# Channel attention, differential attention and mixture-of-experts feed-forward over sixteen images

A Trainium2 kernel in raw Bass, and a series of changes to it. Each change is traced through the code, then its result is given.

Each of the `B` = 16 batches passes through a channel-attention stage, eight heads of differential attention with group normalisation, and a shared expert plus eight routed experts. The tensor queue writes matmuls into the eight banks of `ps`; the scalar queue does the exponentials, square roots and tanh; the vector queue does reductions, residual additions and the low parts of the splits into high and low parts. The sync queue loads `xin`, builds `stack`, its maximum rows included, by DMA, and stores `res` into `out`. The sync, scalar, vector and tensor queues loop over the batches on their own, and counting semaphores order them: within a batch, each threshold is the batch index times the increments per batch, plus the position within the batch. The `stage` buffer is reused under several views, and within the vector queue `link` waits on `step` where one instruction needs the one before.

## The inputs

The reference program's inputs, by name, type and shape:

~~~text
x: float32 [16, 256, 32, 32]
L0_conv_Wq: float32 [32, 256]
L0_conv_bq: float32 [32]
L0_conv_Wk: float32 [32, 256]
L0_conv_bk: float32 [32]
L0_conv_Wv: float32 [32, 256]
L0_conv_bv: float32 [32]
L0_conv_Wo: float32 [256, 32]
L0_conv_bo: float32 [256]
L0_conv_gamma: float32 [1]
L1_attn_K1_w: float32 [256, 256]
L1_attn_K1_b: float32 [256]
L1_attn_Q1_w: float32 [256, 256]
L1_attn_K2_w: float32 [256, 256]
L1_attn_K2_b: float32 [256]
L1_attn_Q2_w: float32 [256, 256]
L1_attn_V_w: float32 [256, 256]
L1_attn_lambda_q1: float32 [8, 1]
L1_attn_lambda_k1: float32 [8, 1]
L1_attn_lambda_q2: float32 [8, 1]
L1_attn_lambda_k2: float32 [8, 1]
L1_attn_gn_w: float32 [256]
L1_attn_gn_b: float32 [256]
L1_attn_out_w: float32 [256, 256]
L1_attn_out_b: float32 [256]
L1_ffn_router: float32 [256, 8]
L1_ffn_shared_gate: float32 [256, 128]
L1_ffn_shared_up: float32 [256, 128]
L1_ffn_shared_down: float32 [128, 256]
L1_ffn_W_gate: float32 [8, 256, 128]
L1_ffn_W_up: float32 [8, 256, 128]
L1_ffn_W_down: float32 [8, 128, 256]
~~~

## The kernel

This version passes the check below.

~~~python
from contextlib import ExitStack
import numpy as np
import concourse.bass as bass
from concourse import mybir
F32 = mybir.dt.float32
F32R = mybir.dt.float32r
ACT = mybir.ActivationFunctionType
ALU = mybir.AluOpType
AX = mybir.AxisListType
P = 128
B, C, N = 16, 256, 1024
CT = C // P
NT = N // P
HALF = 512
NH = N // HALF
CR = 32
NJ = N // CR // 4
HEADS, HD = 8, 32
UNITS = 2 * HEADS
SCALE = float(HD) ** -0.5
E, HID = 8, 128
NE = E + 1
CQ = 256
AUX = 96
KS = AUX + 2
NST, NP = 3, 3
LN_EPS = 1e-5
W_QK = 0
W_V = W_QK + 4 * CT * C
W_O = W_V + CT * C
W_GU = W_O + CT * C
W_R = W_GU + NE * 2 * CT * HID
W_SEL = W_R + CT * E
W_SPLIT = W_SEL + E * P
F_QKV = 0
F_DOWN = F_QKV + CT * 3 * CR
F_WO = F_DOWN + NE * C
F_ID = F_WO + C
F_BLK = F_ID + P
F_IDX = F_BLK + P
F_VEC = F_IDX + NT * E
(V_BK, V_BV, V_BO, V_GAM, V_K1B, V_K2B, V_GNW, V_GNB, V_OUTB, V_LAM, V_BQ) = (
    0, 1, 2, 4, 5, 7, 9, 11, 13, 15, 47)
F_ALL = F_VEC + V_BQ + CR
FRONT = (2, 1, 2, 1, 2, 0, 0, 0)
T_AT = 6
PROJ_STEP = UNITS // 2 - 2
def ring_order():
    order = [("proj", t) for t in range(4)]
    order += [("score", 0, q) for q in range(NT)] + [("turn", 0)]
    for u in range(UNITS):
        if u == PROJ_STEP:
            order += [("proj", 4 + t) for t in range(4)]
        q = 0
        for kt in range(NT):
            if u + 1 < UNITS:
                order += [("score", u + 1, q + i) for i in range(FRONT[kt])]
                q += FRONT[kt]
                if kt == T_AT:
                    order.append(("turn", u + 1))
    return order
RING = ring_order()
RING_AT = {item: n for n, item in enumerate(RING)}
SLOT_USES = [len(range(s, UNITS, NST)) for s in range(NST)]
STACK_DMAS, AUX_DMAS = 5, 2
DVE_STEPS = 125
def build(nc, x, w_split, w_full, out):
    ctx = ExitStack()
    with ctx:
        def sb(name, shape, dt=F32):
            return ctx.enter_context(nc.sbuf_tensor(name, shape, dt))
        def sem(name):
            return ctx.enter_context(nc.semaphore(name))
        wh = sb("w_hi", [P, W_SPLIT], F32R)
        wl = sb("w_lo", [P, W_SEL], F32R)
        wf = sb("w_full", [P, F_ALL])
        ones = sb("ones", [P, CR])
        gbo = sb("gamma_bo", [P, CT])
        nlam = sb("minus_lambda", [P, HEADS])
        xin = sb("x_tile", [P, CT, N])
        res = sb("residual", [P, CT, N])
        xh = sb("act_hi", [P, CT, N], F32R)
        xl = sb("act_lo", [P, CT, N], F32R)
        stage = sb("stage", [P, 2, 4, N])
        stack = sb("stack", [P, NST, 2, N], F32R)
        probs = sb("probs", [P, NP, N])
        vt = sb("v_tokens", [P, NT, C])
        ocm = sb("o_channels", [P, CT, N])
        oh = sb("o_head", [P, 2, CQ])
        rec = sb("recip_sum", [P, CQ])
        ot = sb("o_second", [P, CQ])
        comb_t = sb("combine_rows", [P, N], F32R)
        nm = sb("minus_max", [P, 2, NT])
        mrow = sb("max_rows", [NT, 2, 2, P], F32R)
        small = sb("small", [P, 160])
        route = sb("route", [P, 6, NT * E])
        flat = stage[:, :, :, :].rearrange("p a t n -> p (a t n)")
        xt = flat[:, 0:NT * C].rearrange("p (t c) -> p t c", t=NT)
        qt_sb = flat[:, 2048:2048 + NJ * CR].rearrange("p (j c) -> p j c", j=NJ)
        k4_sb = flat[:, 2304:2304 + NJ * CR].rearrange("p (j c) -> p j c", j=NJ)
        a2_sb = flat[0:CR, 2560:2560 + C]
        at_sb = flat[0:CR, 2816:2816 + 5 * CR].rearrange("p (a c) -> p a c", a=5)
        v_sb = flat[0:CR, 3072:3072 + N]
        on_sb = flat[:, 0:CT * N].rearrange("p (t n) -> p t n", t=CT)
        th = flat[:, 0:2 * HALF].rearrange("p (s n) -> p s n", s=2)
        hid = flat[:, 1024:1024 + 2 * HALF].rearrange("p (s n) -> p s n", s=2)
        gu = flat[:, 2048:2048 + HALF]
        guu = flat[:, 2560:2560 + HALF]
        ps = ctx.enter_context(nc.psum_tensor("psum", [P, 8, HALF], F32))
        def wide(slot):
            return ps[:, 2 * slot:2 * slot + 2, :]
        def ident():
            return wf[:, F_ID:F_ID + P]
        def vec(c, n=1, rows=P):
            return wf[0:rows, F_VEC + c:F_VEC + c + n]
        raw_in, full_in, setup = sem("raw_weights_in"), sem("full_weights_in"), sem("setup_done")
        setup_step = sem("setup_step")
        sel_in, filled = sem("selectors_in"), sem("constants_filled")
        x_in, x_used, y_out = sem("x_in"), sem("x_used"), sem("y_out")
        step = sem("dve_step")
        c_full, c_ready, c_max, c_exp = sem("conv_filled"), sem("conv_ready"), sem("conv_max"), sem("conv_exp")
        t_full, t_var, t_sd, t_rs = sem("tokens_filled"), sem("ln_var"), sem("ln_sd"), sem("ln_rstd")
        n_act, n_dve = sem("ln_normed_act"), sem("ln_normed_dve")
        back_full, back_hi, back_lo = sem("back_filled"), sem("back_hi"), sem("back_lo")
        v_full, v_ready = sem("v_filled"), sem("v_ready")
        ring_full, ring_free = sem("ring_filled"), sem("ring_free")
        proj_hi = sem("proj_hi")
        stack_in = [sem(f"stack_in{s}") for s in range(NST)]
        aux_in = [sem(f"aux_in{s}") for s in range(NST)]
        st_full, p_ready, pv_done = sem("st_filled"), sem("probs_ready"), sem("pv_done")
        o_free, oh_ready = sem("o_free"), sem("o_head_ready")
        o_in = [sem(f"o_in{s}") for s in range(2)]
        g_stat, g_full, g_var, g_sd = sem("gn_stat"), sem("gn_filled"), sem("gn_var"), sem("gn_sd")
        on_ready, on_hi, on_lo = sem("on_ready"), sem("on_hi"), sem("on_lo")
        y1_full, y1_ready = sem("y1_filled"), sem("y1_ready")
        r_full, r_z, r_exp, r_comb = sem("router_filled"), sem("router_z"), sem("router_exp"), sem("combine_ready")
        cb_full, cb_hi, cb_lo = sem("combine_filled"), sem("combine_hi"), sem("combine_lo")
        f_full, f_th, f_hid, f_down, f_out = (
            sem("ffn_filled"), sem("ffn_tanh"), sem("ffn_hidden"), sem("ffn_down"), sem("ffn_out"))
        block = ctx.enter_context(nc.Block())
        @block.sync
        def _(sp):
            sp.dma_start(wf[:, :], w_full).then_inc(full_in, 16)
            sp.dma_start(flat[:, 0:W_SEL], w_split[:, 0:W_SEL]).then_inc(raw_in, 16)
            sp.dma_start(res[:, 0, :], w_split[:, W_SEL:W_SPLIT]).then_inc(sel_in, 16)
            sp.dma_start(xin[:, :, :], x[0].rearrange("(t p) n -> p t n", p=P)).then_inc(x_in, 16)
            def batch(b, more):
                def load_stack(u):
                    if u % 8 == 0:
                        sp.wait_ge(ring_free, b * len(RING) + RING_AT["proj", 4 * (u // 8) + 3] + 1)
                    elif u >= NST:
                        sp.wait_ge(pv_done, b * UNITS * NT + (u - NST + 1) * NT)
                    s, rows, m = u % NST, slice(HD * (u // 2 % 4), HD * (u // 2 % 4) + HD), u % 2
                    st = stack[:, s, :, :].bitcast(F32)
                    parts = ((st[0:HD, :, :], stage[rows, 0, 2 * m:2 * m + 2, :]),
                             (st[HD:2 * HD, 0, :], stage[rows, 1, 2 * m, :]),
                             (st[HD:2 * HD, 1, :], stage[rows, 0, 2 * m + 1, :]),
                             (st[2 * HD:3 * HD, 0, :], stage[rows, 0, 2 * m, :]),
                             (st[2 * HD:3 * HD, 1, :], stage[rows, 1, 2 * m + 1, :]))
                    for dst, src in parts:
                        sp.dma_start(dst, src).then_inc(stack_in[s], 16)
                def load_aux(u):
                    sp.wait_ge(ring_free, b * len(RING) + RING_AT["turn", u] + 1)
                    for part in range(2):
                        sp.dma_start(stack[AUX + part:AUX + part + 1, u % NST, 0, :].bitcast(F32)
                                     .rearrange("p (t n) -> p t n", t=NT),
                                     mrow[:, u % 2, part, :].bitcast(F32)).then_inc(aux_in[u % NST], 16)
                def save_head(h):
                    sp.wait_ge(oh_ready, b * HEADS + h + 1)
                    for c in range(4):
                        sp.dma_start(ocm[HD * (h % 4):HD * (h % 4) + HD, h // 4, c * CQ:(c + 1) * CQ],
                                     oh[HD * c:HD * c + HD, h % 2, :]).then_inc(o_in[h % 2], 16)
                if more:
                    sp.wait_ge(x_used, b * 4 + 4)
                    sp.dma_start(xin[:, :, :], x[b + 1].rearrange("(t p) n -> p t n", p=P)).then_inc(x_in, 16)
                load_stack(0)
                load_stack(1)
                load_aux(0)
                load_stack(2)
                for u in range(UNITS):
                    if u + 1 < UNITS:
                        load_aux(u + 1)
                    if u % 2 == 0 and u:
                        save_head(u // 2 - 1)
                    if u + NST < UNITS:
                        load_stack(u + NST)
                save_head(HEADS - 1)
                for half in range(NH):
                    sp.wait_ge(f_out, b * NH * CT + CT * (half + 1))
                    cols = slice(half * HALF, (half + 1) * HALF)
                    sp.dma_start(out[b].rearrange("(t p) n -> p t n", p=P)[:, :, cols],
                                 res[:, :, cols]).then_inc(y_out, 16)
            with sp.Fori(0, B - 1) as b:
                batch(b, True)
            batch(B - 1, False)
            sp.wait_ge(y_out, B * NH * 16)
        @block.gpsimd
        def _(pool):
            nc.gpsimd.memset(ones[:, :], 1.0).then_inc(filled, 1)
            pool.wait_ge(filled, 1)
            nc.gpsimd.memset(stack[AUX:P, :, 1, :].bitcast(F32), 1.0).then_inc(filled, 1)
            pool.wait_ge(filled, 2)
            nc.gpsimd.memset(comb_t[:, :].bitcast(F32), 0.0).then_inc(filled, 1)
        @block.scalar
        def _(act):
            act.wait_ge(raw_in, 16)
            nc.scalar.activation(wh[:, 0:W_SEL], flat[:, 0:W_SEL], ACT.Copy).then_inc(setup, 1)
            act.wait_ge(sel_in, 16)
            nc.scalar.activation(wh[:, W_SEL:W_SPLIT], res[:, 0, :], ACT.Copy).then_inc(setup, 1)
            act.wait_ge(full_in, 16)
            act.wait_ge(setup_step, 2)
            nc.scalar.activation(small[:, 16:32], small[:, 0:16], ACT.Exp).then_inc(setup_step, 1)
            with act.Fori(0, B) as b:
                act.wait_ge(c_max, b + 1)
                nc.scalar.activation(at_sb[:, 0, :], ps[0:CR, 4, 0:CR], ACT.Exp, bias=small[0:CR, 32:33],
                                     accum_out=small[0:CR, 33:34]).then_inc(c_exp, 1)
                def layer_norm(i):
                    act.wait_ge(t_var, b * 2 + i + 1)
                    nc.scalar.activation(small[:, 64:72], small[:, 56:64], ACT.Sqrt).then_inc(t_sd, 1)
                    act.wait_ge(t_rs, b * 2 + i + 1)
                    for k in range(2):
                        for tt in (2 * k, 2 * k + 1):
                            last = nc.scalar.activation(
                                xt[:, tt, :], ps[:, 4 + k, (tt % 2) * C:(tt % 2 + 1) * C], ACT.Identity,
                                bias=small[:, 80 + tt:81 + tt], scale=small[:, 72 + tt:73 + tt])
                        last.then_inc(n_act, 1)
                    for k in range(4):
                        act.wait_ge(back_full, b * 8 + 4 * i + k + 1)
                        cols = slice((k % 2) * HALF, (k % 2 + 1) * HALF)
                        nc.scalar.activation(xh[:, k // 2, cols], ps[:, k, :], ACT.Copy).then_inc(back_hi, 1)
                layer_norm(0)
                for k in range(4):
                    act.wait_ge(v_full, b * 4 + k + 1)
                    nc.scalar.activation(vt[:, 2 * k:2 * k + 2, :],
                                         ps[:, 4 + k, :].rearrange("p (t c) -> p t c", t=2),
                                         ACT.Copy).then_inc(v_ready, 1)
                def project(g):
                    for t in range(4):
                        n = RING_AT["proj", 4 * g + t]
                        act.wait_ge(ring_full, b * len(RING) + n + 1)
                        if g and t == 0:
                            for s in range(NST):
                                done = len(range(s, 8, NST))
                                act.wait_ge(stack_in[s], (b * SLOT_USES[s] + done) * STACK_DMAS * 16)
                        dst = stage[:, 0, t, :].bitcast(F32R)
                        src = wide(n % 2).rearrange("p h n -> p (h n)")
                        if t % 2 == 0:
                            ins = nc.scalar.activation(dst, src, ACT.Copy, scale=SCALE)
                        else:
                            ins = nc.scalar.activation(dst, src, ACT.Identity,
                                                       bias=vec((V_K1B, V_K2B)[t // 2] + g))
                        ins.then_inc(proj_hi, 1)
                project(0)
                for u in range(UNITS):
                    if u == PROJ_STEP:
                        project(1)
                    for kt in range(NT):
                        k = u * NT + kt
                        if k >= NP:
                            act.wait_ge(pv_done, b * UNITS * NT + k - NP + 1)
                        for half in range(2):
                            act.wait_ge(st_full, b * 2 * UNITS * NT + 2 * k + half + 1)
                            nc.scalar.activation(probs[:, k % NP, half * HALF:(half + 1) * HALF],
                                                 ps[:, 4 + half, :], ACT.Exp).then_inc(p_ready, 1)
                act.wait_ge(g_var, b + 1)
                nc.scalar.activation(small[:, 104:106], small[:, 102:104], ACT.Sqrt).then_inc(g_sd, 1)
                for t in range(CT):
                    act.wait_ge(on_ready, b * CT + t + 1)
                    nc.scalar.activation(xh[:, t, :], on_sb[:, t, :], ACT.Copy).then_inc(on_hi, 1)
                layer_norm(1)
                act.wait_ge(r_z, b + 1)
                nc.scalar.activation(route[:, 1, :], route[:, 0, :], ACT.Exp).then_inc(r_exp, 1)
                for i in range(NH * NE):
                    if i == 1:
                        act.wait_ge(cb_full, b + 1)
                        nc.scalar.activation(comb_t[0:E, :], ps[0:E, 6:8, :].rearrange("p h n -> p (h n)"),
                                             ACT.Copy).then_inc(cb_hi, 1)
                    act.wait_ge(f_full, b * NH * NE + i + 1)
                    if i >= 2:
                        act.wait_ge(f_hid, b * NH * NE + i - 1)
                    nc.scalar.activation(th[:, i % 2, :], ps[:, 2 + 3 * (i % 2), :], ACT.Tanh,
                                         scale=0.5).then_inc(f_th, 1)
        @block.vector
        def _(dve):
            v = nc.vector
            dve.wait_ge(full_in, 16)
            lam = wf[:, F_VEC + V_LAM:F_VEC + V_LAM + 32].rearrange("p (m a h) -> p m a h", m=2, a=2)
            for m in range(2):
                v.tensor_tensor(small[:, 8 * m:8 * m + 8], lam[:, m, 0, :], lam[:, m, 1, :],
                                ALU.mult).then_inc(setup_step, 1)
            v.tensor_scalar(gbo[:, :], vec(V_BO, 2), vec(V_GAM), None, ALU.mult).then_inc(setup, 1)
            dve.wait_ge(setup_step, 3)
            v.tensor_tensor(small[:, 40:48], small[:, 24:32], small[:, 16:24], ALU.subtract).then_inc(setup_step, 1)
            dve.wait_ge(setup_step, 4)
            v.tensor_scalar(nlam[:, :], small[:, 40:48], -0.2, None, ALU.add).then_inc(setup, 1)
            dve.wait_ge(setup, 4)
            v.tensor_tensor(wl[:, :], flat[:, 0:W_SEL], wh[:, 0:W_SEL], ALU.subtract).then_inc(setup, 1)
            dve.wait_ge(setup, 5)
            with dve.Fori(0, B) as b:
                taken = [0]
                def link(ins):
                    taken[0] += 1
                    ins.then_inc(step, 1)
                    dve.wait_ge(step, b * DVE_STEPS + taken[0])
                dve.wait_ge(c_full, b * 7 + 1)
                v.tensor_tensor(qt_sb, ps[:, 0, 0:NJ * CR].rearrange("p (j c) -> p j c", j=NJ),
                                vec(V_BQ, CR).unsqueeze(1).broadcast_to([P, NJ, CR]), ALU.add)
                v.tensor_scalar(k4_sb, ps[:, 1, 0:NJ * CR].rearrange("p (j c) -> p j c", j=NJ),
                                vec(V_BK), None, ALU.add)
                v.tensor_scalar(v_sb, ps[0:CR, 2:4, :].rearrange("p h n -> p (h n)"),
                                vec(V_BV, rows=CR), None, ALU.add).then_inc(c_ready, 1)
                dve.wait_ge(c_full, b * 7 + 2)
                v.tensor_reduce(small[0:CR, 32:33], ps[0:CR, 4, 0:CR], AX.X, ALU.max, negate=True).then_inc(c_max, 1)
                dve.wait_ge(c_exp, b + 1)
                link(v.reciprocal(small[0:CR, 34:35], small[0:CR, 33:34]))
                v.tensor_scalar(at_sb[:, 1:5, :], at_sb[:, 0:1, :].broadcast_to([CR, 4, CR]), small[0:CR, 34:35],
                                None, ALU.mult).then_inc(c_ready, 1)
                dve.wait_ge(c_full, b * 7 + 3)
                v.tensor_scalar(a2_sb, ps[0:CR, 5, 0:C], vec(V_GAM, rows=CR), None, ALU.mult).then_inc(c_ready, 1)
                dve.wait_ge(y_out, b * NH * 16)
                for k in range(4):
                    t, cols = k // 2, slice((k % 2) * HALF, (k % 2 + 1) * HALF)
                    dve.wait_ge(c_full, b * 7 + 4 + k)
                    v.scalar_tensor_tensor(res[:, t, cols], ps[:, k, :], gbo[:, t:t + 1], xin[:, t, cols],
                                           ALU.add, ALU.add).then_inc(x_used, 1)
                def layer_norm(i):
                    for k in range(4):
                        dve.wait_ge(t_full, b * 8 + 4 * i + k + 1)
                        for tt in (2 * k, 2 * k + 1):
                            v.bn_stats(small[:, 112 + 6 * (tt % 8):118 + 6 * (tt % 8)],
                                       ps[:, 4 + k, (tt % 2) * C:(tt % 2 + 1) * C]).then_inc(step, 1)
                            taken[0] += 1
                    dve.wait_ge(step, b * DVE_STEPS + taken[0])
                    even, odd = small[:, 113:160:6], small[:, 116:160:6]
                    link(v.tensor_tensor(small[:, 40:48], even, odd, ALU.add))
                    v.tensor_tensor(small[:, 48:56], small[:, 114:160:6], small[:, 117:160:6],
                                    ALU.add).then_inc(step, 1)
                    taken[0] += 1
                    link(v.tensor_tensor(small[:, 88:96], even, odd, ALU.subtract))
                    link(v.scalar_tensor_tensor(small[:, 88:96], small[:, 88:96], 0.25, small[:, 88:96],
                                                ALU.mult, ALU.mult))
                    link(v.tensor_scalar(small[:, 48:56], small[:, 48:56], 1.0 / C, LN_EPS, ALU.mult, ALU.add))
                    v.tensor_tensor(small[:, 56:64], small[:, 48:56], small[:, 88:96], ALU.add).then_inc(t_var, 1)
                    dve.wait_ge(t_sd, b * 2 + i + 1)
                    link(v.reciprocal(small[:, 72:80], small[:, 64:72]))
                    v.scalar_tensor_tensor(small[:, 80:88], small[:, 40:48], -0.5, small[:, 72:80],
                                           ALU.mult, ALU.mult).then_inc(t_rs, 1)
                    dve.wait_ge(t_rs, b * 2 + i + 1)
                    for k in range(2, 4):
                        for tt in (2 * k, 2 * k + 1):
                            last = v.tensor_scalar(xt[:, tt, :], ps[:, 4 + k, (tt % 2) * C:(tt % 2 + 1) * C],
                                                   small[:, 72 + tt:73 + tt], small[:, 80 + tt:81 + tt],
                                                   ALU.mult, ALU.add)
                        last.then_inc(n_dve, 1)
                    for k in range(4):
                        cols = slice((k % 2) * HALF, (k % 2 + 1) * HALF)
                        dve.wait_ge(back_hi, b * 8 + 4 * i + k + 1)
                        v.tensor_tensor(xl[:, k // 2, cols], ps[:, k, :], xh[:, k // 2, cols],
                                        ALU.subtract).then_inc(back_lo, 1)
                layer_norm(0)
                def ring_step(item):
                    n = RING_AT[item]
                    dve.wait_ge(ring_full, b * len(RING) + n + 1)
                    flat_in = wide(n % 2).rearrange("p h n -> p (h n)")
                    if item[0] == "proj":
                        t = item[1] % 4
                        dve.wait_ge(proj_hi, b * 8 + item[1] + 1)
                        dst, hi = stage[:, 1, t, :].bitcast(F32R), stage[:, 0, t, :]
                        bias = vec((V_K1B, V_K2B)[t // 2] + item[1] // 4)
                        v.scalar_tensor_tensor(dst, flat_in, SCALE if t % 2 == 0 else bias, hi,
                                               ALU.mult if t % 2 == 0 else ALU.add,
                                               ALU.subtract).then_inc(ring_free, 1)
                    elif item[0] == "score":
                        _, u, q = item
                        v.tensor_reduce(nm[:, u % 2, q:q + 1], flat_in, AX.X, ALU.max,
                                        negate=True).then_inc(ring_free, 1)
                    else:
                        u = item[1]
                        if u >= 2:
                            s = (u - 2) % NST
                            dve.wait_ge(aux_in[s], (b * SLOT_USES[s] + (u - 2) // NST + 1) * AUX_DMAS * 16)
                        rows = ps[0:NT, 2 * (n % 2), 0:P]
                        link(v.tensor_copy(mrow[:, u % 2, 0, :], rows))
                        v.tensor_tensor(mrow[:, u % 2, 1, :], rows, mrow[:, u % 2, 0, :],
                                        ALU.subtract).then_inc(ring_free, 1)
                def head_out(u):
                    h = u // 2
                    dve.wait_ge(pv_done, b * UNITS * NT + (u + 1) * NT)
                    bank = 6 + u % 2
                    dve.wait_ge(o_free, b * UNITS + u)
                    link(v.reciprocal(rec[:, :], ps[:, bank, CQ:2 * CQ]))
                    if u % 2 == 0:
                        if h >= 2:
                            dve.wait_ge(o_in[h % 2], (b * (HEADS // 2) + h // 2) * 4 * 16)
                        v.tensor_tensor(oh[:, h % 2, :], ps[:, bank, 0:CQ], rec[:, :], ALU.mult).then_inc(o_free, 1)
                    else:
                        v.scalar_tensor_tensor(ot[:, :], ps[:, bank, 0:CQ], nlam[:, h:h + 1], rec[:, :],
                                               ALU.mult, ALU.mult).then_inc(o_free, 1)
                        dve.wait_ge(o_free, b * UNITS + u + 1)
                        v.tensor_tensor(oh[:, h % 2, :], oh[:, h % 2, :], ot[:, :], ALU.add).then_inc(oh_ready, 1)
                for item in RING[:RING_AT["turn", 0] + 1]:
                    ring_step(item)
                for u in range(UNITS):
                    if u == PROJ_STEP:
                        for t in range(4):
                            ring_step(("proj", 4 + t))
                    if u + 1 < UNITS:
                        for q in range(3):
                            ring_step(("score", u + 1, q))
                    if u:
                        head_out(u - 1)
                    if u + 1 < UNITS:
                        for q in range(3, NT):
                            ring_step(("score", u + 1, q))
                        ring_step(("turn", u + 1))
                head_out(UNITS - 1)
                for s in range(2):
                    dve.wait_ge(o_in[s], (b + 1) * (HEADS // 2) * 4 * 16)
                for t in range(CT):
                    for half in range(NH):
                        v.bn_stats(small[:, 112 + 12 * t + 6 * half:118 + 12 * t + 6 * half],
                                   ocm[:, t, half * HALF:(half + 1) * HALF]).then_inc(step, 1)
                        taken[0] += 1
                dve.wait_ge(step, b * DVE_STEPS + taken[0])
                means = small[:, 113:136:3]
                g_mean, g_sq = small[:, 0:8], small[:, 8:16]
                v.tensor_copy(g_mean, means).then_inc(step, 1)
                taken[0] += 1
                link(v.tensor_tensor(small[:, 16:24], means, means, ALU.mult))
                link(v.scalar_tensor_tensor(g_sq, small[:, 114:136:3], 4.0 / N, small[:, 16:24],
                                            ALU.mult, ALU.add))
                v.tensor_reduce(small[:, 92:96], small[:, 0:16].rearrange("p (a n) -> p a n", n=4), AX.X,
                                ALU.add).then_inc(g_stat, 1)
                dve.wait_ge(g_full, b + 1)
                link(v.tensor_copy(small[:, 96:100], ps[:, 0, 0:4]))
                link(v.tensor_tensor(small[:, 100:102], small[:, 96:98], small[:, 96:98], ALU.mult))
                link(v.tensor_tensor(small[:, 100:102], small[:, 98:100], small[:, 100:102], ALU.subtract))
                v.tensor_scalar(small[:, 102:104], small[:, 100:102], LN_EPS, None, ALU.add).then_inc(g_var, 1)
                dve.wait_ge(g_sd, b + 1)
                link(v.reciprocal(small[:, 106:108], small[:, 104:106]))
                link(v.tensor_tensor(small[:, 106:108], small[:, 106:108], vec(V_GNW, 2), ALU.mult))
                link(v.tensor_tensor(small[:, 108:110], small[:, 96:98], small[:, 106:108], ALU.mult))
                link(v.tensor_tensor(small[:, 108:110], vec(V_GNB, 2), small[:, 108:110], ALU.subtract))
                for t in range(CT):
                    v.tensor_scalar(on_sb[:, t, :], ocm[:, t, :], small[:, 106 + t:107 + t],
                                    small[:, 108 + t:109 + t], ALU.mult, ALU.add).then_inc(on_ready, 1)
                for t in range(CT):
                    dve.wait_ge(on_hi, b * CT + t + 1)
                    v.tensor_tensor(xl[:, t, :], on_sb[:, t, :], xh[:, t, :], ALU.subtract).then_inc(on_lo, 1)
                for k in range(4):
                    t, cols = k // 2, slice((k % 2) * HALF, (k % 2 + 1) * HALF)
                    dve.wait_ge(y1_full, b * 4 + k + 1)
                    v.scalar_tensor_tensor(res[:, t, cols], ps[:, k, :], vec(V_OUTB + t), res[:, t, cols],
                                           ALU.add, ALU.add).then_inc(y1_ready, 1)
                layer_norm(1)
                def r3(i):
                    return route[:, i, :].rearrange("p (t e) -> p t e", t=NT)
                def wide8(col):
                    return small[:, col:col + NT].unsqueeze(2).broadcast_to([P, NT, E])
                dve.wait_ge(r_full, b + 1)
                lg = ps[:, 0, 0:NT * E].rearrange("p (t e) -> p t e", t=NT)
                link(v.tensor_reduce(small[:, 0:8], lg, AX.X, ALU.max, negate=True))
                v.tensor_tensor(r3(0), lg, wide8(0), ALU.add).then_inc(r_z, 1)
                dve.wait_ge(r_exp, b + 1)
                link(v.tensor_reduce(small[:, 0:8], r3(1), AX.X, ALU.add))
                link(v.reciprocal(small[:, 8:16], small[:, 0:8]))
                link(v.tensor_tensor(r3(0), r3(1), wide8(8), ALU.mult))
                idx = wf[:, F_IDX:F_IDX + NT * E].rearrange("p (t e) -> p t e", t=NT)
                source = 0
                for rank in range(2):
                    link(v.tensor_reduce(small[:, 0:8], r3(source), AX.X, ALU.max))
                    link(v.tensor_tensor(r3(1), r3(source), wide8(0), ALU.is_equal))
                    link(v.tensor_tensor(r3(1), r3(1), idx, ALU.mult))
                    link(v.tensor_reduce(small[:, 8:16], r3(1), AX.X, ALU.max))
                    link(v.tensor_tensor(r3(2 + rank), r3(1), wide8(8), ALU.is_equal))
                    if rank == 0:
                        link(v.scalar_tensor_tensor(r3(4), r3(2), -2.0, r3(0), ALU.mult, ALU.add))
                        source = 4
                link(v.tensor_tensor(r3(2), r3(2), r3(3), ALU.add))
                v.tensor_tensor(r3(5), r3(2), r3(0), ALU.mult).then_inc(r_comb, 1)
                for i in range(NH * NE):
                    half, e = divmod(i, NE)
                    if i == 1:
                        dve.wait_ge(cb_hi, b + 1)
                        v.tensor_tensor(comb_t[32:32 + E, :], ps[0:E, 6:8, :].rearrange("p h n -> p (h n)"),
                                        comb_t[0:E, :], ALU.subtract).then_inc(cb_lo, 1)
                    bank = 2 + 3 * (i % 2)
                    dve.wait_ge(f_th, b * NH * NE + i + 1)
                    dve.wait_ge(f_hid, b * NH * NE + i)
                    link(v.scalar_tensor_tensor(gu, th[:, i % 2, :], 1.0, ps[:, bank, :], ALU.add, ALU.mult))
                    if i >= 2:
                        dve.wait_ge(f_down, b * NH * NE + i - 1)
                    if e == 0:
                        v.scalar_tensor_tensor(hid[:, i % 2, :], gu, 0.5, ps[:, bank + 1, :],
                                               ALU.mult, ALU.mult).then_inc(f_hid, 1)
                    else:
                        link(v.tensor_tensor(guu, gu, ps[:, bank + 1, :], ALU.mult))
                        v.tensor_tensor(hid[:, i % 2, :], guu, ps[:, bank + 2, :], ALU.mult).then_inc(f_hid, 1)
                    if e == NE - 1:
                        dve.wait_ge(f_down, b * NH * NE + i + 1)
                        for t in range(CT):
                            cols = slice(half * HALF, (half + 1) * HALF)
                            v.tensor_tensor(res[:, t, cols], ps[:, t, :], res[:, t, cols],
                                            ALU.add).then_inc(f_out, 1)
                assert taken[0] == DVE_STEPS, taken[0]
        @block.tensor
        def _(pe):
            mm = nc.tensor.matmul
            def split_mm(dst, w, wn, act_cols, first=True, last=True):
                n, ins = 0, None
                for kt in range(CT):
                    for wt, xx in ((wh, xh), (wl, xh), (wh, xl)):
                        ins = mm(dst, wt[:, w + kt * wn[0]:w + kt * wn[0] + wn[1]], xx[:, kt, act_cols],
                                 start=(first and n == 0), stop=(last and n == 3 * CT - 1))
                        n += 1
                return ins
            pe.wait_ge(full_in, 16)
            pe.wait_ge(setup, 5)
            pe.wait_ge(filled, 3)
            with pe.Fori(0, B) as b:
                pe.wait_ge(x_in, b * 16 + 16)
                pe.wait_ge(f_out, b * NH * CT)
                xq = xin[:, :, :].rearrange("p t (c j q) -> p t j q c", c=CR, j=NJ)
                xk = xin[:, :, :].rearrange("p t (j q d) -> p t q j d", q=4, d=CR)
                wq = wf[:, F_QKV:F_QKV + CT * 3 * CR].rearrange("p (t w c) -> p t w c", t=CT, w=3)
                for j in range(NJ):
                    for kt in range(CT):
                        for q in range(4):
                            mm(ps[CR * q:CR * q + CR, 0, j * CR:(j + 1) * CR], xq[:, kt, j, q, :], wq[:, kt, 0, :],
                               start=(kt == 0), stop=(kt == CT - 1))
                for q in range(4):
                    for kt in range(CT):
                        mm(ps[CR * q:CR * q + CR, 1, 0:NJ * CR], wq[:, kt, 1, :], xk[:, kt, q, :, :],
                           start=(kt == 0), stop=(kt == CT - 1))
                for half in range(NH):
                    for kt in range(CT):
                        last = mm(ps[0:CR, 2 + half, :], wq[:, kt, 2, :],
                                  xin[:, kt, half * HALF:(half + 1) * HALF], start=(kt == 0), stop=(kt == CT - 1))
                last.then_inc(c_full, 1)
                pe.wait_ge(c_ready, b * 3 + 1)
                for j in range(NJ):
                    last = mm(ps[0:CR, 4, 0:CR], qt_sb[:, j, :], k4_sb[:, j, :], start=(j == 0), stop=(j == NJ - 1))
                last.then_inc(c_full, 1)
                pe.wait_ge(c_ready, b * 3 + 2)
                mm(ps[:, 5, 0:C], at_sb[:, 1:5, :].rearrange("p a c -> p (a c)"), wf[0:CR, F_WO:F_WO + C], start=True, stop=True).then_inc(c_full, 1)
                pe.wait_ge(c_ready, b * 3 + 3)
                for k in range(4):
                    mm(ps[:, k, :], a2_sb[:, (k // 2) * P:(k // 2 + 1) * P], v_sb[:, (k % 2) * HALF:(k % 2 + 1) * HALF],
                       start=True, stop=True).then_inc(c_full, 1)
                def layer_norm(i):
                    if i == 0:
                        pe.wait_ge(x_used, b * 4 + 4)
                    else:
                        pe.wait_ge(y1_ready, b * 4 + 4)
                    for tt in range(NT):
                        for ct in range(CT):
                            last = nc.tensor.transpose(ps[:, 4 + tt // 2, (tt % 2) * C + ct * P:(tt % 2) * C + ct * P + P],
                                                       res[:, ct, tt * P:(tt + 1) * P], ident())
                        if tt % 2:
                            last.then_inc(t_full, 1)
                    pe.wait_ge(n_act, b * 4 + 2 * i + 2)
                    pe.wait_ge(n_dve, b * 4 + 2 * i + 2)
                    for k in range(4):
                        for q in range(4):
                            tt = 4 * (k % 2) + q
                            last = nc.tensor.transpose(ps[:, k, q * P:(q + 1) * P],
                                                       xt[:, tt, (k // 2) * P:(k // 2 + 1) * P], ident())
                        last.then_inc(back_full, 1)
                    pe.wait_ge(back_lo, b * 8 + 4 * i + 4)
                layer_norm(0)
                for tt in range(NT):
                    n = 0
                    for kt in range(CT):
                        for xx, wt in ((xh, wh), (xh, wl), (xl, wh)):
                            last = mm(ps[:, 4 + tt // 2, (tt % 2) * C:(tt % 2 + 1) * C], xx[:, kt, tt * P:(tt + 1) * P],
                                      wt[:, W_V + kt * C:W_V + (kt + 1) * C], start=(n == 0), stop=(n == 5))
                            n += 1
                    if tt % 2:
                        last.then_inc(v_full, 1)
                def ring_step(item):
                    n = RING_AT[item]
                    if n >= 2:
                        pe.wait_ge(ring_free, b * len(RING) + n - 1)
                    slot = wide(n % 2)
                    if item[0] == "proj":
                        g, t = divmod(item[1], 4)
                        for half in range(NH):
                            last = split_mm(slot[:, half, :], W_QK + t * CT * C + g * P, (C, P),
                                            slice(half * HALF, (half + 1) * HALF))
                    elif item[0] == "score":
                        _, u, q = item
                        s = u % NST
                        if q == 0:
                            pe.wait_ge(stack_in[s], (b * SLOT_USES[s] + u // NST + 1) * STACK_DMAS * 16)
                        for half in range(NH):
                            last = mm(slot[:, half, :], stack[0:AUX, s, 0, q * P:(q + 1) * P],
                                      stack[0:AUX, s, 1, half * HALF:(half + 1) * HALF], start=True, stop=True)
                    else:
                        u = item[1]
                        pe.wait_ge(ring_free, b * len(RING) + RING_AT["score", u, NT - 1] + 1)
                        last = nc.tensor.transpose(slot[0:NT, 0, 0:P], nm[:, u % 2, :], ident())
                    last.then_inc(ring_full, 1)
                def weighted(u, kt):
                    h, k, bank = u // 2, u * NT + kt, 6 + u % 2
                    pe.wait_ge(p_ready, b * 2 * UNITS * NT + 2 * k + 2)
                    if kt == 0 and u >= 2:
                        pe.wait_ge(o_free, b * UNITS + u - 1)
                    for part in range(2):
                        for c in range(4):
                            lhs = vt[:, kt, HD * h:HD * h + HD] if part == 0 else ones[:, :]
                            last = mm(ps[HD * c:HD * c + HD, bank, part * CQ:(part + 1) * CQ], lhs,
                                      probs[:, k % NP, c * CQ:(c + 1) * CQ], start=(kt == 0 and part == 0),
                                      stop=(kt == NT - 1), skip_group_check=True)
                    last.then_inc(pv_done, 1)
                for item in RING[:RING_AT["turn", 0] + 1]:
                    ring_step(item)
                pe.wait_ge(v_ready, b * 4 + 4)
                for u in range(UNITS):
                    if u == PROJ_STEP:
                        for t in range(4):
                            ring_step(("proj", 4 + t))
                    s = u % NST
                    pe.wait_ge(aux_in[s], (b * SLOT_USES[s] + u // NST + 1) * AUX_DMAS * 16)
                    q = 0
                    for kt in range(NT):
                        k = u * NT + kt
                        for half in range(NH):
                            if k >= 1:
                                pe.wait_ge(p_ready, b * 2 * UNITS * NT + 2 * k + half - 1)
                            mm(ps[:, 4 + half, :], stack[0:KS, s, 1, kt * P:(kt + 1) * P],
                               stack[0:KS, s, 0, half * HALF:(half + 1) * HALF], start=True,
                               stop=True).then_inc(st_full, 1)
                        if u + 1 < UNITS:
                            for _ in range(FRONT[kt]):
                                ring_step(("score", u + 1, q))
                                q += 1
                        if k >= 1:
                            weighted(*divmod(k - 1, NT))
                        if u + 1 < UNITS and kt == T_AT:
                            ring_step(("turn", u + 1))
                weighted(UNITS - 1, NT - 1)
                pe.wait_ge(g_stat, b + 1)
                mm(ps[:, 0, 0:4], wf[:, F_BLK:F_BLK + P], small[:, 92:96], start=True, stop=True).then_inc(g_full, 1)
                pe.wait_ge(on_lo, b * CT + CT)
                for k in range(4):
                    split_mm(ps[:, k, :], W_O + (k // 2) * P, (C, P),
                             slice((k % 2) * HALF, (k % 2 + 1) * HALF)).then_inc(y1_full, 1)
                layer_norm(1)
                for tt in range(NT):
                    n = 0
                    for kt in range(CT):
                        for xx, wt in ((xh, wh), (xh, wl), (xl, wh)):
                            last = mm(ps[:, 0, tt * E:(tt + 1) * E], xx[:, kt, tt * P:(tt + 1) * P],
                                      wt[:, W_R + kt * E:W_R + (kt + 1) * E], start=(n == 0), stop=(n == 5))
                            n += 1
                last.then_inc(r_full, 1)
                def down(i):
                    half, e = divmod(i, NE)
                    pe.wait_ge(f_hid, b * NH * NE + i + 1)
                    if e == 0 and half:
                        pe.wait_ge(f_out, b * NH * CT + CT * half)
                    for t in range(CT):
                        last = mm(ps[:, t, :], wf[:, F_DOWN + e * C + t * P:F_DOWN + e * C + (t + 1) * P],
                                  hid[:, i % 2, :], start=(e == 0), stop=(e == NE - 1))
                    last.then_inc(f_down, 1)
                for i in range(NH * NE):
                    half, e = divmod(i, NE)
                    cols = slice(half * HALF, (half + 1) * HALF)
                    if i == 1:
                        pe.wait_ge(r_comb, b + 1)
                        for tt in range(NT):
                            last = nc.tensor.transpose(ps[0:E, 6 + tt // 4, (tt % 4) * P:(tt % 4 + 1) * P],
                                                       route[:, 5, tt * E:(tt + 1) * E], ident())
                        last.then_inc(cb_full, 1)
                        pe.wait_ge(cb_lo, b + 1)
                    if i >= 2:
                        pe.wait_ge(f_hid, b * NH * NE + i - 1)
                    bank = 2 + 3 * (i % 2)
                    for part in range(2):
                        last = split_mm(ps[:, bank + part, :], W_GU + (2 * e + part) * CT * HID, (HID, HID), cols)
                    if e:
                        last = mm(ps[:, bank + 2, :], wh[:, W_SEL + (e - 1) * P:W_SEL + e * P], comb_t[:, cols],
                                  start=True, stop=True)
                    last.then_inc(f_full, 1)
                    if i:
                        down(i - 1)
                down(NH * NE - 1)
def kernel(**inputs):
    import concourse.bacc as bacc
    from concourse.bass_utils import run_bass_kernel_spmd
    a = {k: np.asarray(v) for k, v in inputs.items()}
    def by_rows(w):
        return w.reshape(CT, P, -1).transpose(1, 0, 2).reshape(P, -1)
    def spread(vec):
        return np.broadcast_to(vec.reshape(1, -1), (P, vec.size))
    def column(vec):
        return vec.reshape(-1, P).T
    def pad(w):
        return np.concatenate([w, np.zeros((P - w.shape[0], w.shape[1]), np.float32)])
    L0, L1, L2 = "L0_conv_", "L1_attn_", "L1_ffn_"
    parts = [by_rows(a[L1 + n].T) for n in ("Q1_w", "K1_w", "Q2_w", "K2_w", "V_w", "out_w")]
    parts += [by_rows(a[L2 + "shared_gate"]), by_rows(a[L2 + "shared_up"])]
    for e in range(E):
        parts += [by_rows(a[L2 + "W_gate"][e]), by_rows(a[L2 + "W_up"][e])]
    parts.append(by_rows(a[L2 + "router"]))
    sel = np.zeros((P, E, P), np.float32)
    for e in range(E):
        sel[e, e] = sel[32 + e, e] = 0.5
    parts.append(sel.reshape(P, -1))
    w_split = np.ascontiguousarray(np.concatenate(parts, 1))
    qkv = np.concatenate([a[L0 + "Wq"].T, a[L0 + "Wk"].T, a[L0 + "Wv"].T], 1)
    group = np.arange(P) // 64
    blk = (group[:, None] == group[None, :]).astype(np.float32) / 256
    idx = np.tile(E - np.arange(E, dtype=np.float32), (P, NT))
    full = [by_rows(qkv), a[L2 + "shared_down"]] + [a[L2 + "W_down"][e] for e in range(E)]
    full += [pad(a[L0 + "Wo"].T), np.eye(P, dtype=np.float32), blk, idx]
    full += [np.tile(a[L0 + "bk"], 4)[:, None], pad(a[L0 + "bv"][:, None]), column(a[L0 + "bo"]),
             spread(a[L0 + "gamma"]), column(a[L1 + "K1_b"]), column(a[L1 + "K2_b"]), column(a[L1 + "gn_w"]),
             column(a[L1 + "gn_b"]), column(a[L1 + "out_b"])]
    full += [spread(a[L1 + "lambda_" + n]) for n in ("q1", "k1", "q2", "k2")] + [spread(a[L0 + "bq"])]
    w_full = np.ascontiguousarray(np.concatenate(full, 1))
    arrays = {"x_dram": np.ascontiguousarray(a["x"].reshape(B, C, N)), "w_split_dram": w_split,
              "w_full_dram": w_full}
    nc = bacc.Bacc("TRN2", target_bir_lowering=False, num_devices=1)
    args = [nc.dram_tensor(k, w.shape, mybir.dt.from_np(w.dtype), kind="ExternalInput").ap()
            for k, w in arrays.items()]
    out = nc.dram_tensor("y_dram", (B, C, N), F32, kind="ExternalOutput").ap()
    build(nc, *args, out)
    r = run_bass_kernel_spmd(nc, [arrays], core_ids=[0])
    return r.results[0]["y_dram"].reshape(B, C, 32, 32)
~~~

## The check

Each version is built for the chip and then run in the instruction-level simulator with its race detector on. The run must end, and the outputs must be finite and agree with the reference within bounds. A version can fail by a data race (a PSUM bank conflict among them), a semaphore race, a deadlock, NaN or inf, wrong values, a read of memory that it has not written, or a refusal by the build. The simulator fills memory that was never written with NaN and refuses most reads of bytes that still belong to an earlier tile.

## Change 1, to the kernel above

~~~diff
--- before.py
+++ after.py
@@ -193,7 +193,7 @@
             with sp.Fori(0, B - 1) as b:
                 batch(b, True)
             batch(B - 1, False)
-            sp.wait_ge(y_out, B * NH * 16)
+            sp.wait_ge(y_out, (B + 1) * NH * 16)
         @block.gpsimd
         def _(pool):
             nc.gpsimd.memset(ones[:, :], 1.0).then_inc(filled, 1)
~~~

The change raises the threshold of the sync queue's final wait on `y_out` from `B * NH * 16` to `(B + 1) * NH * 16`. Two things are to be checked: whether the output transfers of all `B` batches together bring `y_out` to the new threshold, and whether the wait can pass only after the last `dma_start` into `out` has landed.

`y_out` is raised by one line only, the store `sp.dma_start(out[b]...` with `.then_inc(y_out, 16)` inside `for half in range(NH)`. `NH` is 2, so a batch adds 32. `batch` runs 15 times under `sp.Fori(0, B - 1)` and once as `batch(B - 1, False)`, which gives 16 × 32 = 512. The new threshold `(B + 1) * NH * 16` is 17 × 32 = 544. The vector queue only waits on `y_out` and adds nothing, so the transfers fall 32 short.

The wait stands behind every output `dma_start` on the sync queue. The Trainium skill's page "DMA: Bandwidth & Descriptors" states that the full 16 of a transfer means that its data has landed, so the count is 512 when the last store has landed. The wait does not pass early; it does not pass at all.

The sync queue is thus parked at 512 against 544. The only queue that raises `y_out` is the parked one, and all its stores are already done. The program cannot end.

Verdict: it deadlocks.

Result: the version deadlocked.

~~~text
DeadlockException: Deadlock detected!
simulate(): machine quiescent with 5 timeline(s) still parked — deadlock:
  The program has branches, so an instruction said to be still to come may never run.
  Core 0: SP is stuck at I-7669 (UnconditionalBranch, just after kernel.py:191): y_out (Sem108) is 512 and must be >= 544. Everything found on this core that adds to it has run; SP I-546 (DMACopy, kernel.py:191) is the last in program order.
  Core 0: ACT is stuck at I-7675 (EventSemaphore): barrier_Pool_Activation_PE_DVE_SP_release (Sem97) is 0 and must be >= 1. PL I-7684 (EventSemaphore) would add 4, but comes 1 instruction after I-7683, where PL is stuck.
[cut]
~~~

## Change 2, to the kernel above

~~~diff
--- before.py
+++ after.py
@@ -186,14 +186,14 @@
                         load_stack(u + NST)
                 save_head(HEADS - 1)
                 for half in range(NH):
-                    sp.wait_ge(f_out, b * NH * CT + CT * (half + 1))
+                    sp.wait_ge(f_out, b * NH * CT + NH * CT + CT * (half + 1))
                     cols = slice(half * HALF, (half + 1) * HALF)
                     sp.dma_start(out[b].rearrange("(t p) n -> p t n", p=P)[:, :, cols],
                                  res[:, :, cols]).then_inc(y_out, 16)
             with sp.Fori(0, B - 1) as b:
                 batch(b, True)
             batch(B - 1, False)
-            sp.wait_ge(y_out, B * NH * 16)
+            sp.wait_ge(y_out, (B + 1) * NH * 16)
         @block.gpsimd
         def _(pool):
             nc.gpsimd.memset(ones[:, :], 1.0).then_inc(filled, 1)
@@ -296,6 +296,8 @@
             dve.wait_ge(setup, 4)
             v.tensor_tensor(wl[:, :], flat[:, 0:W_SEL], wh[:, 0:W_SEL], ALU.subtract).then_inc(setup, 1)
             dve.wait_ge(setup, 5)
+            v.memset(small[:, 0:1], 0.0).then_inc(f_out, NH * CT)
+            v.memset(small[:, 1:2], 0.0).then_inc(y_out, NH * 16)
             with dve.Fori(0, B) as b:
                 taken = [0]
                 def link(ins):
@@ -317,7 +319,7 @@
                                 None, ALU.mult).then_inc(c_ready, 1)
                 dve.wait_ge(c_full, b * 7 + 3)
                 v.tensor_scalar(a2_sb, ps[0:CR, 5, 0:C], vec(V_GAM, rows=CR), None, ALU.mult).then_inc(c_ready, 1)
-                dve.wait_ge(y_out, b * NH * 16)
+                dve.wait_ge(y_out, b * NH * 16 + NH * 16)
                 for k in range(4):
                     t, cols = k // 2, slice((k % 2) * HALF, (k % 2 + 1) * HALF)
                     dve.wait_ge(c_full, b * 7 + 4 + k)
@@ -387,7 +389,8 @@
                     h = u // 2
                     dve.wait_ge(pv_done, b * UNITS * NT + (u + 1) * NT)
                     bank = 6 + u % 2
-                    dve.wait_ge(o_free, b * UNITS + u)
+                    if u:
+                        dve.wait_ge(o_free, b * UNITS + u)
                     link(v.reciprocal(rec[:, :], ps[:, bank, CQ:2 * CQ]))
                     if u % 2 == 0:
                         if h >= 2:
@@ -486,7 +489,8 @@
                                         comb_t[0:E, :], ALU.subtract).then_inc(cb_lo, 1)
                     bank = 2 + 3 * (i % 2)
                     dve.wait_ge(f_th, b * NH * NE + i + 1)
-                    dve.wait_ge(f_hid, b * NH * NE + i)
+                    if i:
+                        dve.wait_ge(f_hid, b * NH * NE + i)
                     link(v.scalar_tensor_tensor(gu, th[:, i % 2, :], 1.0, ps[:, bank, :], ALU.add, ALU.mult))
                     if i >= 2:
                         dve.wait_ge(f_down, b * NH * NE + i - 1)
@@ -519,7 +523,7 @@
             pe.wait_ge(filled, 3)
             with pe.Fori(0, B) as b:
                 pe.wait_ge(x_in, b * 16 + 16)
-                pe.wait_ge(f_out, b * NH * CT)
+                pe.wait_ge(f_out, b * NH * CT + NH * CT)
                 xq = xin[:, :, :].rearrange("p t (c j q) -> p t j q c", c=CR, j=NJ)
                 xk = xin[:, :, :].rearrange("p t (j q d) -> p t q j d", q=4, d=CR)
                 wq = wf[:, F_QKV:F_QKV + CT * 3 * CR].rearrange("p (t w c) -> p t w c", t=CT, w=3)
~~~

The change credits `f_out` and `y_out` with one batch through two setup memsets, raises several waits accordingly, and skips two vector waits at `u == 0` and `i == 0`. Two things are to be checked: whether the `f_out` wait in `down` holds second-half matmuls until first-half additions have read `ps[:, t, :]`, and whether other waits order writes of `rec` and `gu` after their last readers.

Second-half accumulation begins in `down(9)`, where `e == 0`. Its threshold `b * NH * CT + CT * half` is 4b + 2, while the setup credit of 4 and 4 per earlier batch already make `f_out` 4b + 4, so that line holds nothing. `pe.wait_ge(f_hid, b * NH * NE + i + 1)` does: 18b + 10 comes from the `hid` write of vector iteration 9. The two additions of iteration 8 stand earlier on that queue, and the `gu` instruction, waited for in `link`, lies between. The Trainium skill's page "PSUM — Partial Sum Buffer" states that the vector queue is strictly first in, first out, so once the `gu` instruction has finished, the additions ahead of it have read banks 0 and 1.

Before `u == 0`, the last reader of `rec` is unit 15's `scalar_tensor_tensor` into `ot`, and `dve.wait_ge(o_free, b * UNITS + u + 1)` follows it directly. Before `i == 0`, the last reader of `gu` is iteration 17's `guu` product inside `link`, which waits on `step`.

Each raised wait grows by exactly its credit: 4 on `f_out`, 32 on `y_out`, whose total is 32 + 512 = 544.

Verdict: it passes the check.

Result: the version passed the check.

## Change 3, on top of change 2

~~~diff
--- before.py
+++ after.py
@@ -662,7 +662,7 @@
                     half, e = divmod(i, NE)
                     pe.wait_ge(f_hid, b * NH * NE + i + 1)
                     if e == 0 and half:
-                        pe.wait_ge(f_out, b * NH * CT + CT * half)
+                        pe.wait_ge(f_out, b * NH * CT + NH * CT + CT * half)
                     for t in range(CT):
                         last = mm(ps[:, t, :], wf[:, F_DOWN + e * C + t * P:F_DOWN + e * C + (t + 1) * P],
                                   hid[:, i % 2, :], start=(e == 0), stop=(e == NE - 1))
~~~

The change adds `NH * CT` to the `f_out` threshold that `down` waits for before the second half's first matmuls. Two things are to be checked: whether the setup credit and the first half's additions together reach that threshold without the second half, and whether passing it means that both additions have read `ps[:, t, :]` before it is overwritten.

The setup memset adds `NH * CT` = 4 to `f_out`, and each batch adds 4, two per half, so batch b starts from 4b + 4. With `half` = 1 the new threshold is 4b + 6. The first-half additions run in vector iteration 8 after `dve.wait_ge(f_down, b * NH * NE + i + 1)`, which is 18b + 9 and is supplied by `down(8)`. The tensor queue calls `down(8)` in its iteration 9 and `down(9)` in iteration 10, so nothing that the additions need lies behind the new wait. They bring `f_out` to 4b + 6.

The second-half additions need `f_down` at 18b + 18. That comes from `down(17)`, which stands behind `down(9)` on the tensor queue, so they cannot supply any of the count. The value 4b + 6 therefore contains both first-half additions. Each increment is attached to its addition, and the Trainium skill's page "PSUM — Partial Sum Buffer" states that such updates fire on completion. Banks 0 and 1 have been read before `down(9)` overwrites them with `start=(e == 0)`.

Verdict: it passes the check.

Result: the version passed the check.

## Change 4, on top of change 3

~~~diff
--- before.py
+++ after.py
@@ -523,7 +523,7 @@
             pe.wait_ge(filled, 3)
             with pe.Fori(0, B) as b:
                 pe.wait_ge(x_in, b * 16 + 16)
-                pe.wait_ge(f_out, b * NH * CT + NH * CT)
+                pe.wait_ge(f_out, b * NH * CT)
                 xq = xin[:, :, :].rearrange("p t (c j q) -> p t j q c", c=CR, j=NJ)
                 xk = xin[:, :, :].rearrange("p t (j q d) -> p t q j d", q=4, d=CR)
                 wq = wf[:, F_QKV:F_QKV + CT * 3 * CR].rearrange("p (t w c) -> p t w c", t=CT, w=3)
~~~

The change lowers the tensor queue's `f_out` wait at the top of each batch from `b * NH * CT + NH * CT` to `b * NH * CT`. Two things are to be checked: whether the previous batch's last additions have read banks 0 and 1 of `ps` before new matmuls write them, and whether the readers of banks 2 and 3 have finished by then.

A batch ends on the vector queue with two instructions `v.tensor_tensor(res[:, t, cols], ps[:, t, :], ...`, which read banks 0 and 1. Before them `f_out` holds the credit 4, plus 4 for each of b − 1 batches, plus 2 for the first half: 4b + 2. The threshold for batch b is now 4b; for batch 1 it is 4, which the setup memset alone supplies. The `x_in` wait does not help, because the sync queue loads the next `xin` near the top of the preceding batch, after `x_used`. The tensor queue's last order with the vector queue is the `f_hid` wait in `down(17)`, and that `hid` write stands before the additions.

Banks 2 and 3 were last read in iteration 16, where `bank` is 2. The `gu` instruction waits for `f_th`, `gu` and `guu` are inside `link`, and `down(16)` waits for the `hid` write after them. These readers have finished.

The first new matmul writes `ps[CR * q:CR * q + CR, 0, ...]`, bank 0 on partitions 0–31, unordered with the `t` = 0 addition that reads bank 0 on all partitions.

Verdict: it fails with a data race.

Result: the version failed with a data race.

~~~text
PsumBankConflict: PSUM bank conflict (core 0): PE WRITE(psum) and the earlier DVE READ(psum) both use PSUM bank 0, partitions 0-31, and nothing orders them: the earlier instruction is DVE instruction #373 and engine PE is only synchronized with DVE instructions through #372. Two engines may not access one 2048-byte PSUM bank within the same 32-partition quadrant at the same time, reads included and whether or not their bytes overlap (here partitions 0-127 on DVE and 0-31 on PE): the bank is one single-ported RAM per partition and the hardware does not arbitrate. On trn2 the NEFF runs to completion and NRT reports TRAINIUM_NC_ERROR_TYPE_PSUM_COLLISION (NRT_EXEC_COMPLETED_WITH_ERR, code 1004), a colliding read can return corrupted data and a colliding Activation or DVE write is mostly dropped; measured for every pairing of a PE write, an Activation read or write and a DVE read or write in one block, clean across quadrants and across banks. Order the two with a semaphore wait, or put them on different banks. (neuron-cc's scheduler fences such pairs, in a pass concourse does not run; Tile serializes the accesses to each PSUM bank.)
[cut]
~~~
